# A change to a kernel

A Trainium2 kernel in raw Bass. Each change is traced through the code before it is run; then its result is given, and at the end why.

## The inputs

From the reference program:

~~~python
kernel_name = 'mk_seq_postln_d1_jaxref_r4_98ecc4'
~~~

The reference program's inputs, by name, type and shape:

~~~text
L0_attn_hidden: float32 [8, 512, 512]
L0_attn_time_decay: float32 [512]
L0_attn_time_first: float32 [512]
L0_attn_time_mix_key: float32 [1, 1, 512]
L0_attn_time_mix_value: float32 [1, 1, 512]
L0_attn_time_mix_receptance: float32 [1, 1, 512]
L0_attn_Wk: float32 [512, 512]
L0_attn_Wv: float32 [512, 512]
L0_attn_Wr: float32 [512, 512]
L0_attn_Wo: float32 [512, 512]
L0_ffn_router_w: float32 [8, 512]
L0_ffn_down_w: float32 [8, 16, 512]
L0_ffn_up_w: float32 [8, 512, 16]
~~~

## The kernel

This version passes the check below. Parts that the changes do not touch are left out, as marked.

~~~python
import math
from contextlib import ExitStack
import concourse.bass as bass
from concourse import mybir
F32 = mybir.dt.float32
F32R = mybir.dt.float32r
ALU = mybir.AluOpType
ACT = mybir.ActivationFunctionType
AX = mybir.AxisListType
NB, T, H = 8, 512, 512
C = H // 128
NT = T // 128
E, I = 8, 16
EI = E * I
HD = EI + E
U = NB * C
LAST = NB - 1
NEG = -1e38
EPS = 1e-5
NKT = 2 * C
NRW = 7
CLIP = 22.0
E_CLIP = math.exp(-CLIP)
TABLES = "natural_log_exp_and_others"
def rwkv_moe_postln(nc, x, xt, vec, wk, wv, wr, wo, dr, up, tri, out):
    with ExitStack() as ctx:
        def sb(name, shape, dt=F32):
            return ctx.enter_context(nc.sbuf_tensor(name, shape, dt))
        def bank(name):
            return ctx.enter_context(nc.psum_tensor(name, [128, 512], F32))
        def sem(name):
            return ctx.enter_context(nc.semaphore(name))
        WKH, WKL = sb("WKH", [128, C, H], F32R), sb("WKL", [128, C, H], F32R)
        WVH, WVL = sb("WVH", [128, C, H], F32R), sb("WVL", [128, C, H], F32R)
        WRH, WRL = sb("WRH", [128, C, H], F32R), sb("WRL", [128, C, H], F32R)
        WOH, WOL = sb("WOH", [128, C, H], F32R), sb("WOL", [128, C, H], F32R)
        DR = sb("DR", [128, C, HD])
        IDN = sb("IDN", [128, 128])
        TRI = sb("TRI", [128, E * E])
        VEC = sb("VEC", [128, 5, C])
        CST = sb("CST", [128, 7, C])
        sb("GAP0", [128, 48])
        XT = sb("XT", [128, C, T + 1])
        XN = [sb(f"XN{i}", [128, NT, H]) for i in range(2)]
        D = sb("D", [128, C, T])
        KT = sb("KT", [128, NKT, T])
        KH, KL = sb("KH", [128, C, T], F32R), sb("KL", [128, C, T], F32R)
        VH, VL = sb("VH", [128, C, T], F32R), sb("VL", [128, C, T], F32R)
        RH, RL = sb("RH", [128, C, T], F32R), sb("RL", [128, C, T], F32R)
        M = sb("M", [128, T + 1])
        sb("GAP1", [128, 8])
        EX = sb("EX", [128, 2, T])
        NUM, DEN = sb("NUM", [128, T + 1]), sb("DEN", [128, T + 1])
        NU, DQ = sb("NU", [128, T]), sb("DQ", [128, T])
        JUNK = sb("JUNK", [128, T])
        RW = sb("RW", [128, NRW, T])
        TH, TL = sb("TH", [128, C, 128], F32R), sb("TL", [128, C, 128], F32R)
        HS = [sb(f"HS{i}", [128, NT, HD]) for i in range(2)]
        GS = sb("GS", [128, 3, NT * E])
        GM = sb("GM", [128, 3, NT])
        SUM1, SQ1, LV1, RS1, NM1 = (sb(n + "1", [128, 3 * NT]) for n in ("SUM", "SQ", "LV", "RS", "NM"))
        ST, MV = sb("ST", [128, 7, 6]), sb("MV", [128, 7, 2])
        SQ2, LV2, RS2 = (sb(n + "2", [128, 3 * NT]) for n in ("SQ", "LV", "RS"))
        SUMU, NMU, ZERO = sb("SUMU", [128, 1]), sb("NMU", [128, 1]), sb("ZERO", [128, 1])
        sb("GAP2", [128, 8])
        with ExitStack() as shared:
            X1T, _, AGT, UP = (shared.enter_context(nc.sbuf_tensor(n, d, F32)) for n, d in
                               (("X1T", [128, C, T]), ("GAP3", [128, 16]), ("AGT", [128, T]), ("UP", [128, H])))
        AGL, AGH, _ = sb("AGL", [128, T], F32R), sb("AGH", [128, T], F32R), sb("X1U", [128, 2, T])
        sb("GAP4", [128, 16])
        UPH, UPL = sb("UPH", [128, H], F32R), sb("UPL", [128, H], F32R)
        PK = [bank("PK0"), bank("PK1")]
        PV, PR = bank("PV"), bank("PR")
        PP, PH, PT, PU = bank("PP"), bank("PH"), bank("PT"), bank("PU")
        UPT = KT[:, 1, :]
        TD, NTD, CC, QB = (CST[:, i, :] for i in range(4))
        KEPT = CST[:, 4:7, :]
        def full(b, which, c):
            if b == 0:
                flat = [h[:, :, :].rearrange("p n h -> p (n h)")[:, 0:T] for h in (DR, *HS)]
                return ((RW[:, 2, :], flat[0], JUNK[:, :], KT[:, NKT - 1, :]), [RW[:, 3 + i, :] for i in range(C)],
                        (AGT[:, :], UP[:, :], flat[1], flat[2]))[which][c]
            if which == 2:
                return D[:, c, :]
            return KT[:, (C * (2 * (b - 1) + which) + c) % NKT, :]
        def xn_at(t):
            b, n = divmod(t, NT)
            return XT[:, n, 1:T + 1] if b == LAST else XN[b % 2][:, n, :]
        def col(t):
            b, n = divmod(t, NT)
            i = NT * (2 if b == LAST else b % 2) + n
            return slice(i, i + 1)
        STEPS = [(b, 0, NT) for b in range(LAST)] + [(LAST, 0, NT // 2), (LAST, NT // 2, NT)]
        spare = EX[:, :, :].rearrange("p a t -> p (a t)")
        def step_of(t):
            b, n = divmod(t, NT)
            return b + (b == LAST and n >= NT // 2)
        class Part:
            def __init__(self, k):
# ... lines 100 to 104 left out
                gm = spare[:, 768:780].rearrange("p (i n) -> p i n", i=3) if tail else GM
                own = KT[:, 2:4, :] if k == LAST - 1 else X1T
                s1, s2, pairs = (M, DEN, NUM) if tail else (own[:, 0, :], own[:, 1, :], own[:, 1, :])
                self.s1, self.s2 = (a[:, EI * lo:EI * hi] for a in (s1, s2))
# ... lines 109 to 114 left out
            def tiled(self, a):
                return a.rearrange("p (n h) -> p n h", n=self.n)
        PARTS = [Part(k) for k in range(len(STEPS))]
        def tail_bank(t, *banks):
            return banks[t % NT][:, :]
        def projected_at(t):
            if t // NT == LAST:
                return tail_bank(t, PP, PT, PK[0], PH)
            return (PU if t // NT == LAST - 1 and t % 2 else PP)[:, :]
        def turned_at(t):
            return tail_bank(t, PK[1], PV, PK[1], PV) if t // NT == LAST else PT[:, :]
        def x1t_at(t):
            b, n = divmod(t, NT)
            if b == LAST:
                return D[:, :, 128 * n:128 * n + 128]
            if b == 0:
                return AGT[:, :].rearrange("p (c t) -> p c t", c=C)
            return X1T[:, 2 + t % 2, :].rearrange("p (c t) -> p c t", c=C)
        def hidden_at(t):
            return ((PR, PP)[t % 2] if t // NT == LAST else PH)[:, 0:HD]
        def up_at(t):
            if t // NT == LAST:
                return tail_bank(t, PT, PK[0], PK[1], PV)
            if t // NT == LAST - 1:
                return tail_bank(t, PV, PR, PP, PU)
            return tail_bank(t, PU, PH, PK[0], PU) if t // NT == LAST - 2 else PU[:, :]
        MEASURED = [NT * (LAST - 2) + 1, NT * LAST + 2, NT * LAST + 3]
        MEASURED1 = [NT * LAST + 1, NT * LAST + 3]
        FINISHED = [NT * LAST + 2, NT * LAST + 3]
        def normalised(t):
            return t + 1 - sum(m <= t for m in FINISHED)
        def squared(t, measured):
            return t + 1 - sum(m <= t for m in measured)
        def hs_at(t):
            p = PARTS[step_of(t)]
            return p.hs[:, t - p.tiles[0], :]
        FIRST, SPLIT = NT, NT * LAST
        ODD = 3 * C
        def by_pool(n):
            return n - (n >= ODD)
        def rw_at(u):
            b, c = divmod(u, C)
            return 2 * (C - 1) - c if b % 2 else c
        def half_at(b, c):
            return C - 1 - c if b % 2 else c
        def first_mix(which, c):
            return c + 1 + C * which if which == 2 else c + 1 + 2 * which + 2 * (c >= 2)
        def halved(t):
            return min(t, SPLIT) - FIRST
        def sems(names):
            return {n: sem("s_" + n) for n in names.split()}
        q = sems("vec ws00 ws01 ws02 ws10 ws11 ws12 ws20 ws21 ws22 wo dr up tri out0 out1 out2 out3 xt0 xt1 xt2 xt3 xn0 xn1 xn2 xn3 xm0 xm1 xm2 xm3 "
                 "rh rl7 woh wol wol1 th tl cm idn etd td cc hw lwk lwv lwr z0 om y "
                 "d kt hi lo k v r kc vc rc m w rl eb ea eq den p num bb c e rr t g ln f rw "
                 "wo_ res st1 mv1 sq1 lv1 rs1 nm1 nrp tr x1t h hc gx gm gd gr gs gw gt ge gq ga gk gg "
                 "sa se sl sg sh agd agt agc up_ res2 st2 mv2 sq2 lv2 rs2 nrm2 fin fina upx upm upc uph upl upt utc agl rl1")
        block = ctx.enter_context(nc.Block())
        SLOTS = range(U)
        def tiles_of(s):
            if s < C:
                return []
            if s < C * LAST:
                return [s - C]
            return list(range(NT * (LAST - 1), NT * LAST))[2 * (s - C * LAST):2 * (s - C * LAST) + 2]
        def batch(b):
            return 0 <= b < NB
        def gated(s):
            if s == U - 1:
                return LAST - 1
            return s // C - 2 if s % C == 1 and batch(s // C - 2) else None
        @block.sync
        def _(eng):
            def load_xt(b, c):
                if b:
                    eng.wait_ge(q["kt"], 3 * C * (b - 1) + 2 * C + c + 1)
                eng.dma_start(XT[:, c, 1:T + 1], xt[b, 128 * c:128 * c + 128, :]).then_inc(q[f"xt{c}"], 16)
            def load_xn(b, n):
                if b == LAST:
                    eng.wait_ge(q["kt"], 3 * C * NB)
                    eng.dma_start(XT[:, n, 1:T + 1], x[b, 128 * n:128 * n + 128, :]).then_inc(q[f"xt{n}"], 16)
                    return
                if b >= 2:
                    eng.wait_ge(q[f"out{n}"], 16 * (b - 1))
                eng.dma_start(XN[b % 2][:, n, :], x[b, 128 * n:128 * n + 128, :])\
                   .then_inc(q[f"x{'nm'[b % 2]}{n}"], 16)
            def store(b, n):
                if NT * b + n == FINISHED[0]:
                    eng.wait_ge(q["fin"], 1)
                else:
                    eng.wait_ge(q["nrm2"], normalised(NT * b + n))
                eng.dma_start(out[b, 128 * n:128 * n + 128, :], xn_at(NT * b + n)).then_inc(q[f"out{n}"], 16)
            def load_w(dst, src, s, lo=0, hi=H):
                eng.dma_start(dst[:, :, lo:hi], src.rearrange("(c p) n -> p c n", p=128)[:, :, lo:hi])\
                   .then_inc(q[s], 16)
            eng.dma_start(VEC[:, :, :], vec).then_inc(q["vec"], 16)
            load_xt(0, 0)
            load_xt(0, 1)
            load_w(X1T, wk, "ws00", 0, 128)
            load_xt(0, 2)
            load_xt(0, 3)
# ... lines 215 to 219 left out
            for c in range(C):
                load_xt(1, c)
            eng.dma_start(TRI[:, :], tri).then_inc(q["tri"], 16)
            eng.wait_ge(q["lwk"], C)
            eng.wait_ge(q["k"], C)
            load_w(X1T, wo, "wo")
            load_w(DR, dr, "dr", 0, HD)
            eng.wait_ge(q["lwv"], C)
            eng.wait_ge(q["v"], C)
# ... lines 229 to 234 left out
            for n in range(NT):
                load_xn(1, n)
            eng.dma_start(UP[:, :], up).then_inc(q["up"], 16)
            for b in range(1, LAST):
                if b == LAST - 1:
                    eng.wait_ge(q["lo"], by_pool(3 * C * (LAST - 1) + C + 2))
                    eng.dma_start(UPT, up).then_inc(q["upt"], 16)
                if b >= 2:
                    store(b - 2, 0)
# ... lines 244 to 257 left out
            for n in range(NT):
                eng.wait_ge(q[f"out{n}"], 16 * NB)
        @block.tensor
        def _(eng):
            def whole(dst, stage, u, which):
                o = slice(128 * u, 128 * u + 128)
                eng.wait_ge(q[f"ws{which}{min(u, 2)}"], 16)
                for c in range(C):
                    if u == 0:
                        eng.wait_ge(q["kt"], first_mix(which, c))
                    last = eng.matmul(dst[:, :], stage[:, c, o], full(0, which, c), start=(c == 0), stop=(c == C - 1))
                return last
            def split(dst, weights, high, low, u, which, freed):
                b, j = divmod(u, C)
                o = slice(128 * j, 128 * j + 128)
                wh, wl = weights
                first = j == 0
                if b == 1:
                    eng.wait_ge(q["hw"], which + 1)
                    eng.wait_ge(q[("lwk", "lwv", "lwr")[which]], j + 1)
                for c in range(C):
                    if first:
                        eng.wait_ge(q["hi"], C * (3 * (b - 1) + which) + c + 1)
                    eng.matmul(dst[:, :], wh[:, c, o], high[:, c, :], start=(c == 0), stop=False)
                    eng.matmul(dst[:, :], wl[:, c, o], high[:, c, :], start=False, stop=False)
                    if first and C * (3 * (b - 1) + which) + c + 1 == ODD:
                        eng.wait_ge(q["rl1"], 1)
                    elif first:
                        eng.wait_ge(q["lo"], by_pool(C * (3 * (b - 1) + which) + c + 1))
                    last = eng.matmul(dst[:, :], wh[:, c, o], low[:, c, :], start=False, stop=(c == C - 1))
                    if j == C - 1 and c < C - 1:
                        last.then_inc(q[freed], 1)
                return last
            def key(u):
                if u >= 2:
                    eng.wait_ge(q["num"], u - 1)
                last = split(PK[u % 2], (WKH, WKL), KH, KL, u, 0, "kc") if u >= C else whole(PK[u % 2], X1T, u, 0)
                last.then_inc(q["k"], 1)
            def value(u):
                eng.wait_ge(q["c"], u)
                last = split(PV, (WVH, WVL), VH, VL, u, 1, "vc") if u >= C else whole(PV, XN[0], u, 1)
                last.then_inc(q["v"], 1)
            def rec(u):
                eng.wait_ge(q["rw"], u)
                last = split(PR, (WRH, WRL), RH, RL, u, 2, "rc") if u >= C else whole(PR, XN[1], u, 2)
                last.then_inc(q["r"], 1)
            def by_high(t, chunks, high):
                for c in chunks:
                    eng.matmul(projected_at(t), high(c), WOH[:, c, :], start=(c == 0), stop=False)
                    eng.matmul(projected_at(t), high(c), WOL[:, c, :], start=False, stop=False)
            def by_low(t, chunks, low):
                for c in chunks:
                    last = eng.matmul(projected_at(t), low(c), WOH[:, c, :], start=False, stop=(c == C - 1))
                return last
            def project(t):
                b, n = divmod(t, NT)
                if t == 0:
                    eng.wait_ge(q["wo"], 16)
                else:
                    eng.wait_ge(q["res"], t - (b == LAST - 1 and n > 0))
                if b == LAST - 1 and n == 1:
                    eng.wait_ge(q["res2"], NT * (LAST - 2))
# ... lines 320 to 334 left out
            def tokens(t):
                return slice(128 * (t % NT), 128 * (t % NT) + 128)
            def project_high(t):
                n = t % NT
                if n == 0:
                    eng.wait_ge(q["res"], NT * LAST)
                elif n == 1:
                    eng.wait_ge(q["x1t"], NT * LAST)
# ... lines 343 to 348 left out
            def project_low(t):
                eng.wait_ge(q["rl7"], C - 1)
                by_low(t, range(C - 1), lambda c: KL[:, c, tokens(t)])
            def project_rest(t):
                eng.wait_ge(q["rh"], C)
                by_high(t, range(C - 1, C), lambda c: KH[:, c, tokens(t)])
                eng.wait_ge(q["rl7"], C)
                by_low(t, range(C - 1, C), lambda c: KL[:, c, tokens(t)]).then_inc(q["wo_"], 1)
# ... lines 357 to 373 left out
            def hidden(t):
                b, n = divmod(t, NT)
                if t == 0:
                    eng.wait_ge(q["dr"], 16)
                if b == LAST and n == 0:
                    eng.wait_ge(q["rw"], U)
                elif b == LAST and n == 1:
                    eng.wait_ge(q["res"], NT * LAST + 1)
                elif b == LAST:
                    eng.wait_ge(q["hc"], t - 1)
# ... lines 384 to 390 left out
            def ffn_turn(k):
# ... lines 392 to 397 left out
                elif k == LAST - 1:
                    eng.wait_ge(q["res"], NT * LAST + 2)
                elif k == LAST - 2:
                    eng.wait_ge(q["res"], NT * LAST)
                else:
                    eng.wait_ge(q["res2"], NT * k)
# ... lines 404 to 407 left out
            def ffn_up(t):
# ... lines 409 to 423 left out
                elif b == LAST - 2 and 0 < n < NT - 1:
                    eng.wait_ge(q["res"], NT * LAST + 5 - n)
                elif LAST - 2 <= b < LAST and n:
                    eng.wait_ge(q["res2"], NT * (LAST - 2) + (1 if b == LAST - 2 else NT))
# ... lines 428 to 505 left out
            hidden(t7 + 2)
            ffn_up(t5 + 2)
            hidden(t7 + 3)
            ffn_up(t5 + 3)
            ffn_up(t6)
            ffn_turn(LAST)
            ffn_up(t6 + 1)
            ffn_up(t6 + 2)
            ffn_turn(LAST + 1)
            ffn_up(t6 + 3)
            for t in range(t7, NT * NB):
                ffn_up(t)
        @block.scalar
        def _(eng):
            eng.preload_act_table_set(TABLES)
            def act(s, *a, **k):
                eng.activation(*a, **k).then_inc(q[s], 1)
            def decay_gates(u):
                j, w, ex = u % C, PK[u % 2], EX
                eng.wait_ge(q["w"], u + 1)
                if u:
                    eng.wait_ge(q["num"], u)
                    eng.wait_ge(q["bb"], u)
                    eng.wait_ge(q["e"], u)
                if u == 0:
                    eng.wait_ge(q["cc"], 2)
                act("rl", ex[:, 0, :], w[:, :], ACT.Relu, scale=-1.0)
                act("rl", ex[:, 1, :], w[:, :], ACT.Relu, bias=QB[:, j:j + 1], scale=-1.0)
                act("rl", w[:, :], w[:, :], ACT.Relu)
            def decay_exps(u):
                w, ex = PK[u % 2], EX
                eng.wait_ge(q["rl"], 3 * u + 1)
                act("eb", ex[:, 0, :], ex[:, 0, :], ACT.Exp, scale=-1.0)
                eng.wait_ge(q["rl"], 3 * u + 3)
                act("ea", w[:, :], w[:, :], ACT.Exp, scale=-1.0)
                act("eq", ex[:, 1, :], ex[:, 1, :], ACT.Exp, bias=CLIP, scale=-1.0)
            def receptance(u):
                eng.wait_ge(q["r"], u + 1)
                act("rr", PR[:, :], PR[:, :], ACT.Relu, bias=CLIP)
                eng.wait_ge(q["rr"], u + 1)
                act("t", PR[:, :], PR[:, :], ACT.Exp, scale=-1.0)
            def log_g(u):
                eng.wait_ge(q["g"], u + 1)
                act("ln", PR[:, :], PR[:, :], ACT.Ln, scale=math.exp(CLIP))
            def factor(u):
                eng.wait_ge(q["ln"], u + 1)
                act("f", PR[:, :], PR[:, :], ACT.Exp, scale=-1.0)
            def highs(b, which, chunks=range(C)):
                high, done, freed = ((KH, "k", "kc"), (VH, "v", "vc"), (RH, "r", "rc"))[which]
                for c in chunks:
                    eng.wait_ge(q["kt"], C * (3 * b + which) + c + 1)
                    if b > 1 and c < C - 1:
                        eng.wait_ge(q[freed], (C - 1) * (b - 2) + c + 1)
                    elif b > 1:
                        eng.wait_ge(q[done], C * b)
                    act("hi", high[:, c, :], full(b, which, c), ACT.Copy)
            def spread(t):
                if t in MEASURED1:
                    i = MEASURED1.index(t)
                    eng.wait_ge(q["mv1"], i + 1)
                    act("lv1", LV1[:, col(t)], MV[:, 5 + i, 1:2], ACT.Ln, bias=EPS)
                else:
                    eng.wait_ge(q["res"], t + 1)
                    act("sq1", JUNK[:, :], xn_at(t), ACT.Square, bias=SUM1[:, col(t)], scale=-float(H),
                        accum_out=SQ1[:, col(t)])
                    eng.wait_ge(q["sq1"], squared(t, MEASURED1))
                    act("lv1", LV1[:, col(t)], SQ1[:, col(t)], ACT.Ln, bias=EPS, scale=float(H) ** -3)
                eng.wait_ge(q["lv1"], t + 1)
                act("rs1", RS1[:, col(t)], LV1[:, col(t)], ACT.Exp, scale=-0.5)
            def spread2(t, n=1):
                cols = slice(col(t).start, col(t).start + n)
                if t in MEASURED:
                    i = MEASURED.index(t)
                    eng.wait_ge(q["mv2"], i + n)
                    eng.activation(LV2[:, cols], MV[:, i:i + n, 1], ACT.Ln, bias=EPS).then_inc(q["lv2"], n)
                else:
                    for u in range(t, t + n):
                        eng.wait_ge(q["res2"], u + 1)
                        act("sq2", JUNK[:, :] if u == t else KT[:, 0, :], xn_at(u), ACT.Square, accum_out=SQ2[:, col(u)])
                    eng.wait_ge(q["sq2"], squared(t + n - 1, MEASURED))
                    eng.activation(LV2[:, cols], SQ2[:, cols], ACT.Ln, bias=EPS, scale=1.0 / H).then_inc(q["lv2"], n)
                eng.wait_ge(q["lv2"], t + n)
                eng.activation(RS2[:, cols], LV2[:, cols], ACT.Exp, scale=-0.5).then_inc(q["rs2"], n)
            def square2(t, junk):
                eng.wait_ge(q["res2"], t + 1)
                act("sq2", junk, xn_at(t), ACT.Square, accum_out=SQ2[:, col(t)])
            def root2(t, n):
                cols = slice(col(t).start, col(t).start + n)
                eng.wait_ge(q["sq2"], squared(t + n - 1, MEASURED))
                eng.activation(LV2[:, cols], SQ2[:, cols], ACT.Ln, bias=EPS, scale=1.0 / H).then_inc(q["lv2"], n)
                eng.wait_ge(q["lv2"], t + n)
                eng.activation(RS2[:, cols], LV2[:, cols], ACT.Exp, scale=-0.5).then_inc(q["rs2"], n)
            def turned(t):
                eng.wait_ge(q["tr"], t + 1)
                if t == NT * LAST:
                    eng.wait_ge(q["lo"], by_pool(3 * C * LAST))
                elif t == FIRST:
                    eng.wait_ge(q["wol"], 1)
                    eng.wait_ge(q["wol1"], 1)
                elif t and t < FIRST:
                    eng.wait_ge(q["h"], t)
                elif FIRST + 2 <= t < NT * LAST:
                    eng.wait_ge(q["h"], t - 1)
                act("x1t", x1t_at(t), turned_at(t).rearrange("p (c t) -> p c t", c=C), ACT.Copy)
            def halve(t):
                b, n = divmod(t, NT)
                eng.wait_ge(q["rw"], C * (b + 1))
                eng.wait_ge(q["wo_"], t)
                i = NRW - C if b % 2 else 0
                act("th", TH[:, :, :], RW[:, i:i + C, 128 * n:128 * n + 128], ACT.Copy)
            def last_highs(*chunks):
                for c in chunks:
                    eng.wait_ge(q["k"], U)
                    eng.wait_ge(q["rw"], C * LAST + c + 1)
                    act("rh", KH[:, c, :], RW[:, rw_at(C * LAST + c), :], ACT.Copy)
            def hidden_copy(t):
                eng.wait_ge(q["h"], t + 1)
                act("hc", hs_at(t), hidden_at(t), ACT.Copy)
            def ffn_in(k):
                p = PARTS[k]
                eng.wait_ge(q["hc"], p.tiles[-1] + 1)
                eng.wait_ge(q["agd"], min(k, LAST))
                if k < LAST - 1:
                    eng.wait_ge(q["up_"], NT * k)
                elif k == LAST - 1:
                    eng.wait_ge(q["lo"], by_pool(3 * C * LAST))
                act("sa", p.tiled(p.s1), p.hs[:, :, 0:EI], ACT.Relu, bias=CLIP)
                eng.wait_ge(q["gd"], k + 1)
                act("gx", p.gs[0], p.gs[0], ACT.Exp)
                eng.wait_ge(q["sa"], k + 1)
                act("se", p.s1, p.s1, ACT.Exp, scale=-1.0)
                eng.wait_ge(q["se"], k + 1)
                act("sl", p.s1, p.s1, ACT.Ln, bias=1.0, scale=math.exp(CLIP))
                eng.wait_ge(q["sl"], k + 1)
                act("sg", p.s1, p.s1, ACT.Exp, scale=-1.0)
            def ffn_out(k):
                p = PARTS[k]
                eng.wait_ge(q["agt"], k + 1)
                if k < LAST - 1:
                    eng.wait_ge(q["up_"], NT * k)
                elif k == LAST - 1:
                    eng.wait_ge(q["rw"], U)
                act("agc", p.agt, p.turned_at, ACT.Copy)
            eng.wait_ge(q["vec"], 16)
            act("etd", NTD, VEC[:, 0, :], ACT.Exp)
            def high_weights(i):
                stage, high = ((X1T, WKH), (XN[0], WVH), (XN[1], WRH))[i]
                for n in range(3):
                    eng.wait_ge(q[f"ws{i}{n}"], 16)
                act("hw", high[:, :, :], stage[:, :, :], ACT.Copy)
            def shifted(which, c):
                if which == 0:
                    eng.wait_ge(q[f"xt{c}"], 16)
                act("y", full(0, which, c), XT[:, c, 0:T], ACT.Copy, scale=KEPT[:, which, c:c + 1])
            eng.wait_ge(q["om"], 1)
            eng.wait_ge(q["cm"], 1)
            for c in (0, 1):
                shifted(0, c)
# ... lines 664 to 675 left out
            for s in SLOTS:
# ... lines 677 to 714 left out
                if s == 3:
                    highs(1, 2, range(1, 2))
                if not C - 1 <= s < C * LAST:
                    log_g(s)
                    factor(s)
# ... lines 720 to 733 left out
                if j == 3 and s < U - 1 and batch(b - 2):
                    spread2(t2 + 1)
                for t in now[:1]:
                    spread(t)
                for t in now[:1] if j < 3 and 1 < b < LAST else []:
                    halve(t + 1)
                if j == 2 and batch(b + 1):
                    highs(b + 1, 1, range(2))
                if s == C:
                    eng.wait_ge(q["wo"], 16)
                    act("woh", WOH[:, :, :], X1T[:, :, :], ACT.Copy)
                if j == 0 and batch(b - 3):
                    spread2(t3 + 3)
                if s == 3:
                    highs(1, 2, range(2, C))
                if s == 2 * C:
                    eng.wait_ge(q["up"], 16)
                    act("upx", JUNK[:, :], UP[:, :], ACT.Copy, accum_out=SUMU[:, :])
                if s == 2 * C + 1:
                    eng.wait_ge(q["upc"], 1)
                    eng.wait_ge(q["h"], NT)
                    act("uph", UPH[:, :], UP[:, :], ACT.Copy)
                for t in past[1:] if s < U - 2 else []:
                    hidden_copy(t)
                if s == U - 2:
                    last_highs(0, 1)
                    ffn_out(b - 2)
            t5, t6, t7 = (NT * (LAST - i) for i in (2, 1, 0))
            last_highs(3)
            ffn_in(LAST - 1)
            spread(t7)
            spread(t7 + 1)
            spread(t7 + 2)
            turned(t7)
            spread(t7 + 3)
            turned(t7 + 1)
            hidden_copy(t7)
            turned(t7 + 2)
            ffn_out(LAST - 1)
            hidden_copy(t7 + 1)
            ffn_in(LAST)
            turned(t7 + 3)
            hidden_copy(t7 + 2)
            square2(t5, JUNK[:, :])
            hidden_copy(t7 + 3)
            ffn_in(LAST + 1)
            root2(t5, 1)
            spread2(t5 + 1)
            square2(t5 + 2, JUNK[:, :])
            ffn_out(LAST)
            square2(t5 + 3, KT[:, 0, :])
            root2(t5 + 2, 2)
            ffn_out(LAST + 1)
            spread2(t6, 2)
            spread2(t6 + 2, 2)
            spread2(t7, 2)
            spread2(t7 + 2)
            spread2(t7 + 3)
            eng.wait_ge(q["rs2"], NT * NB)
            act("fina", xn_at(t7 + 3), xn_at(t7 + 3), ACT.Copy, scale=RS2[:, col(t7 + 3)])
            eng.wait_ge(q["fina"], 1)
            eng.dma_start(out[LAST, 128 * 3:128 * 4, :], xn_at(t7 + 3)).then_inc(q["out3"], 16)
        @block.vector
        def _(eng):
            def scan_max(u):
                j = u % C
                eng.wait_ge(q["k"], u + 1)
                eng.wait_ge(q["w"], u)
                eng.tensor_tensor_scan(M[:, 1:T + 1], TD[:, j:j + 1].to_broadcast([128, T]), PK[u % 2][:, :], NEG,
                                       ALU.add, ALU.max).then_inc(q["m"], 1)
            def lead(u):
                j, pk = u % C, PK[u % 2]
                eng.wait_ge(q["m"], u + 1)
                eng.scalar_tensor_tensor(out=pk[:, :], in0=pk[:, :], scalar=NTD[:, j:j + 1],
                                         in1=M[:, 0:T], op0=ALU.add, op1=ALU.subtract).then_inc(q["w"], 1)
            def scan_den(u):
                eng.wait_ge(q["eb"], u + 1)
                eng.wait_ge(q["ea"], u + 1)
                eng.wait_ge(q["e"], u)
                eng.tensor_tensor_scan(DEN[:, 1:T + 1], PK[u % 2][:, :], EX[:, 0, :], 0.0, ALU.mult, ALU.add)\
                   .then_inc(q["den"], 1)
            def value_kept(u):
                b = EX[:, 0, :]
                eng.wait_ge(q["v"], u + 1)
                eng.wait_ge(q["den"], u + 1)
                eng.tensor_tensor(b, b, PV[:, :], ALU.mult).then_inc(q["p"], 1)
            def value_now(u):
                eng.wait_ge(q["eq"], u + 1)
                eng.wait_ge(q["p"], u + 1)
                eng.tensor_tensor(PV[:, :], EX[:, 1, :], PV[:, :], ALU.mult).then_inc(q["bb"], 1)
            def scan_num(u):
                eng.wait_ge(q["p"], u + 1)
                eng.wait_ge(q["c"], u)
                eng.tensor_tensor_scan(NUM[:, 1:T + 1], PK[u % 2][:, :], EX[:, 0, :], 0.0, ALU.mult, ALU.add)\
                   .then_inc(q["num"], 1)
            def numerator(u):
                eng.wait_ge(q["num"], u + 1)
                eng.wait_ge(q["bb"], u + 1)
                eng.wait_ge(q["rw"], u)
                eng.tensor_tensor(NU[:, :], NUM[:, 0:T], PV[:, :], ALU.add).then_inc(q["c"], 1)
            def gate(u):
                eng.wait_ge(q["e"], u + 1)
                eng.wait_ge(q["t"], u + 1)
                eng.scalar_tensor_tensor(out=PR[:, :], in0=PR[:, :], scalar=E_CLIP, in1=DQ[:, :],
                                         op0=ALU.add, op1=ALU.mult).then_inc(q["g"], 1)
            def weigh(u):
                eng.wait_ge(q["f"], u + 1)
                eng.wait_ge(q["c"], u + 1)
                if u >= NRW:
                    over = NT * ((u - NRW) // C + 1)
                    if FIRST < over <= SPLIT:
                        eng.wait_ge(q["tl"], halved(over))
                    else:
                        eng.wait_ge(q["wo_"], over)
                eng.tensor_tensor(RW[:, rw_at(u), :], NU[:, :], PR[:, :], ALU.mult).then_inc(q["rw"], 1)
            def mix(b, which, c):
# ... lines 850 to 856 left out
                eng.scalar_tensor_tensor(out=full(b, which, c), in0=D[:, c, :], scalar=VEC[:, 2 + which, c:c + 1],
                                         in1=XT[:, c, 0:T], op0=ALU.mult, op1=ALU.add).then_inc(q["kt"], 1)
            def first_mixes(which, *chunks):
                for c in chunks:
                    eng.wait_ge(q["y"], first_mix(which, c))
                    eng.scalar_tensor_tensor(out=full(0, which, c), in0=XT[:, c, 1:T + 1], scalar=VEC[:, 2 + which, c:c + 1],
                                             in1=full(0, which, c), op0=ALU.mult, op1=ALU.add).then_inc(q["kt"], 1)
            def mixes(b, which, *chunks):
                if batch(b):
                    for c in chunks:
                        mix(b, which, c)
            def residual(t):
                b, n = divmod(t, NT)
                if b == LAST:
                    eng.wait_ge(q[f"xt{n}"], 16 * (NB + 1))
                else:
                    eng.wait_ge(q[f"x{'nm'[b % 2]}{n}"], 16 * (b // 2 + 1))
                eng.wait_ge(q["wo_"], t + 1)
                eng.scalar_tensor_tensor(out=xn_at(t), in0=projected_at(t), scalar=1.0, in1=xn_at(t), op0=ALU.mult,
                                         op1=ALU.add, accum_out=SUM1[:, col(t)]).then_inc(q["res"], 1)
            def residual2(t):
                eng.wait_ge(q["up_"], t + 1)
                eng.tensor_tensor(xn_at(t), up_at(t), xn_at(t), ALU.add).then_inc(q["res2"], 1)
            def moments(t):
                i = MEASURED1.index(t)
                eng.wait_ge(q["res"], t + 1)
                eng.bn_stats(ST[:, 5 + i, :], xn_at(t)).then_inc(q["st1"], 1)
                eng.wait_ge(q["st1"], i + 1)
                eng.bn_aggr(MV[:, 5 + i, :], ST[:, 5 + i, :]).then_inc(q["mv1"], 1)
            def finish(t):
                eng.wait_ge(q["rs2"], t + 1)
                eng.tensor_scalar(xn_at(t), xn_at(t), RS2[:, col(t)], None, ALU.mult).then_inc(q["fin"], 1)
            def moments2(t):
                i = MEASURED.index(t)
                eng.wait_ge(q["res2"], t + 1)
                eng.bn_stats(ST[:, i, :], xn_at(t)).then_inc(q["st2"], 1)
                eng.wait_ge(q["st2"], i + 1)
                eng.bn_aggr(MV[:, i, :], ST[:, i, :]).then_inc(q["mv2"], 1)
            def over(a, n):
                return a.unsqueeze(2).to_broadcast([128, n, E])
            def gate_scores(k):
                p = PARTS[k]
                eng.wait_ge(q["hc"], p.tiles[-1] + 1)
                eng.tensor_reduce(p.gm[0], p.hs[:, :, EI:HD], AX.X, ALU.max).then_inc(q["gm"], 1)
                eng.wait_ge(q["gm"], k + 1)
                eng.tensor_tensor(p.tiled(p.gs[0]), p.hs[:, :, EI:HD], over(p.gm[0], p.n), ALU.subtract)\
                   .then_inc(q["gd"], 1)
            def gate_top(k):
                p = PARTS[k]
                def pick(i):
                    return p.hs[:, :, EI:HD].unsqueeze(i).to_broadcast([128, p.n, E, E])
                gt, eq = (g.rearrange("p (n e f) -> p n e f", n=p.n, e=E) for g in (p.gt, p.eq))
                tri = TRI[:, :].rearrange("p (e f) -> p e f", e=E).unsqueeze(1).to_broadcast([128, p.n, E, E])
                if k == 0:
                    eng.wait_ge(q["tri"], 16)
                if k < LAST:
                    eng.wait_ge(q["agd"], k)
# ... lines 914 to 919 left out
                eng.wait_ge(q["ge"], k + 1)
                eng.tensor_tensor(eq, eq, tri, ALU.mult).then_inc(q["gq"], 1)
                eng.wait_ge(q["gx"], k + 1)
                eng.tensor_reduce(p.gm[1], p.tiled(p.gs[0]), AX.X, ALU.add).then_inc(q["gs"], 1)
                eng.wait_ge(q["gq"], k + 1)
                eng.wait_ge(q["gt"], k + 1)
                eng.tensor_tensor(p.gt, p.gt, p.eq, ALU.add).then_inc(q["ga"], 1)
                eng.wait_ge(q["gs"], k + 1)
                eng.reciprocal(p.gm[2], p.gm[1]).then_inc(q["gr"], 1)
                eng.wait_ge(q["ga"], k + 1)
                eng.tensor_reduce(p.tiled(p.gs[2]), gt, AX.X, ALU.add).then_inc(q["gk"], 1)
                eng.wait_ge(q["gr"], k + 1)
                eng.tensor_tensor(p.tiled(p.gs[1]), p.tiled(p.gs[0]), over(p.gm[2], p.n), ALU.mult)\
# ... lines 933 to 937 left out
            def gated_low(k):
                eng.wait_ge(q["agc"], k + 1)
                eng.tensor_tensor(AGL[:, :], PARTS[k].turned_at, AGH[:, :].bitcast(F32), ALU.subtract)\
                   .then_inc(q["agl"], 1)
            def silu_of(k):
                p = PARTS[k]
                eng.wait_ge(q["sg"], k + 1)
                eng.tensor_tensor(p.tiled(p.s1), p.tiled(p.s1), p.hs[:, :, 0:EI], ALU.mult).then_inc(q["sh"], 1)
            def silu_gated(k):
                p = PARTS[k]
                eng.wait_ge(q["sh"], k + 1)
                eng.wait_ge(q["gg"], k + 1)
                a, o = (s.rearrange("p (n i) -> p n i", i=I) for s in (p.s1, p.s2))
                eng.tensor_tensor(o, a, p.gs[2].unsqueeze(2).to_broadcast([128, p.n * E, I]), ALU.mult)\
                   .then_inc(q["agd"], 1)
# ... lines 953 to 956 left out
            eng.wait_ge(q["z0"], 4)
            eng.wait_ge(q["vec"], 16)
            eng.tensor_scalar(KEPT, VEC[:, 2:5, :], -1.0, 1.0, ALU.mult, ALU.add).then_inc(q["om"], 1)
            eng.wait_ge(q["etd"], 1)
            eng.tensor_scalar(TD, NTD, -1.0, None, ALU.mult).then_inc(q["td"], 1)
            eng.wait_ge(q["td"], 1)
            eng.tensor_tensor(CC, TD, VEC[:, 1, :], ALU.add).then_inc(q["cc"], 1)
            eng.wait_ge(q["cc"], 1)
            eng.tensor_scalar(QB, CC, -1.0, CLIP, ALU.mult, ALU.add).then_inc(q["cc"], 1)
            first_mixes(0, 0, 1)
            first_mixes(1, 0, 1)
# ... lines 968 to 1063 left out
            for n in range(NT):
                residual2(t6 + n)
            residual2(t7)
            residual2(t7 + 1)
# ... lines 1068 to 1073 left out
        def _(eng):
            def difference(b, c):
                eng.wait_ge(q[f"xt{c}"], 16 * (b + 1))
                if b >= 2:
                    n = 3 * C * (b - 2) + 2 * C + c + 1
                    eng.wait_ge(q["lo"], by_pool(n))
                    if n == ODD:
                        eng.wait_ge(q["rl1"], 1)
                eng.tensor_tensor(D[:, c, :], XT[:, c, 1:T + 1], XT[:, c, 0:T], ALU.subtract).then_inc(q["d"], 1)
            def lows(b, which, chunks=range(C)):
                hi, lo = ((KH, KL), (VH, VL), (RH, RL))[which]
                for c in chunks:
                    if C * (3 * (b - 1) + which) + c + 1 == ODD:
                        continue
                    eng.wait_ge(q["hi"], C * (3 * (b - 1) + which) + c + 1)
                    eng.tensor_tensor(lo[:, c, :], full(b, which, c), hi[:, c, :].bitcast(F32), ALU.subtract)\
                       .then_inc(q["lo"], 1)
            def silu(k):
                p = PARTS[k]
                eng.wait_ge(q["sg"], k + 1)
                eng.tensor_tensor(p.tiled(p.s1), p.tiled(p.s1), p.hs[:, :, 0:EI], ALU.mult).then_inc(q["sh"], 1)
                eng.wait_ge(q["sh"], k + 1)
                eng.wait_ge(q["gg"], k + 1)
                a, o = (s.rearrange("p (n i) -> p n i", i=I) for s in (p.s1, p.s2))
                eng.tensor_tensor(o, a, p.gs[2].unsqueeze(2).to_broadcast([128, p.n * E, I]), ALU.mult)\
                   .then_inc(q["agd"], 1)
            def low_of_tile(t):
                b, n = divmod(t, NT)
                eng.wait_ge(q["th"], halved(t + 1))
                if t > FIRST:
                    eng.wait_ge(q["wo_"], t)
                i = NRW - C if b % 2 else 0
                eng.tensor_tensor(TL[:, :, :], RW[:, i:i + C, 128 * n:128 * n + 128], TH[:, :, :].bitcast(F32),
                                  ALU.subtract).then_inc(q["tl"], 1)
            def last_lows(*chunks):
                for c in chunks:
                    eng.wait_ge(q["rh"], c + 1)
                    eng.tensor_tensor(KL[:, c, :], RW[:, rw_at(C * LAST + c), :], KH[:, c, :].bitcast(F32), ALU.subtract)\
                       .then_inc(q["rl7"], 1)
            def denominator(u):
                eng.wait_ge(q["den"], u + 1)
                eng.wait_ge(q["eq"], u + 1)
                eng.wait_ge(q["g"], u)
                eng.tensor_tensor(DQ[:, :], DEN[:, 0:T], EX[:, 1, :], ALU.add).then_inc(q["e"], 1)
            def normalise(t):
                i = MEASURED1.index(t) if t in MEASURED1 else None
                total, scale = (SUM1[:, col(t)], -1.0 / H) if i is None else (MV[:, 5 + i, 0:1], -1.0)
                eng.wait_ge(q["rs1"], t + 1)
                eng.tensor_scalar(NM1[:, col(t)], total, RS1[:, col(t)], scale, ALU.mult, ALU.mult)\
                   .then_inc(q["nm1"], 1)
                eng.wait_ge(q["nm1"], t + 1)
                eng.tensor_scalar(xn_at(t), xn_at(t), RS1[:, col(t)], NM1[:, col(t)], ALU.mult, ALU.add)\
                   .then_inc(q["nrp"], 1)
            def normalise2(t):
                eng.wait_ge(q["rs2"], t + 1)
                eng.tensor_scalar(xn_at(t), xn_at(t), RS2[:, col(t)], ZERO[:, :], ALU.mult, ALU.add)\
                   .then_inc(q["nrm2"], 1)
            eng.memset(XT[:, :, 0:1], 0.0).then_inc(q["cm"], 1)
            eng.memset(IDN[:, :], 0.0).then_inc(q["cm"], 1)
            eng.memset(ZERO[:, :], 0.0).then_inc(q["cm"], 1)
            eng.wait_ge(q["cm"], 3)
            eng.affine_select(out=IDN[:, :], in_=IDN[:, :], compare_op=ALU.not_equal, fill=1.0, base=0,
                              pattern=[[-1, 128]], channel_multiplier=1).then_inc(q["idn"], 1)
            def low_weights(i, *blocks):
                stage, high, low, done = ((X1T, WKH, WKL, "lwk"), (XN[0], WVH, WVL, "lwv"), (XN[1], WRH, WRL, "lwr"))[i]
                eng.wait_ge(q["hw"], i + 1)
                for j in blocks:
                    o = slice(128 * j, 128 * j + 128)
                    eng.tensor_tensor(low[:, :, o], stage[:, :, o], high[:, :, o].bitcast(F32), ALU.subtract)\
                       .then_inc(q[done], 1)
            for s in SLOTS:
                b, j = divmod(s, C)
                t2, t3 = NT * (b - 2), NT * (b - 3)
                now, past = tiles_of(s), tiles_of(s - 1)
                denominator(s)
                for t in now[:1] if s == U - 3 else []:
                    low_of_tile(t)
                for t in past[1:]:
                    normalise(t)
                if s == U - 1:
                    last_lows(2)
                if C <= s < 2 * C - 2:
# ... lines 1156 to 1168 left out
                if j == 0 and batch(b - 3):
                    normalise2(t3 + 2)
                if j == 2 and batch(b + 1):
                    lows(b + 1, 0)
# ... lines 1173 to 1178 left out
                if j == 3 and batch(b - 2) and s < U - 1:
                    normalise2(t2)
                if j == 3 and batch(b + 1):
                    lows(b + 1, 2)
                if gated(s) is not None and s < U - 1:
                    silu(gated(s))
                for t in now[:1] if j == 3 and b < LAST else []:
# ... lines 1186 to 1194 left out
                if j == 0 and batch(b - 3):
                    normalise2(t3 + 3)
                if j == 3 and batch(b - 2) and s < U - 1:
                    normalise2(t2 + 1)
                if s == 2 * C:
                    eng.wait_ge(q["upx"], 1)
                    eng.tensor_scalar(NMU[:, :], SUMU[:, :], -1.0 / H, None, ALU.mult).then_inc(q["upm"], 1)
                    eng.wait_ge(q["upm"], 1)
                    eng.tensor_scalar(UP[:, :], UP[:, :], NMU[:, :], None, ALU.add).then_inc(q["upc"], 1)
                if s == 2 * C + 1:
                    eng.wait_ge(q["uph"], 1)
                    eng.tensor_tensor(UPL[:, :], UP[:, :], UPH[:, :].bitcast(F32), ALU.subtract).then_inc(q["upl"], 1)
                if s == U - 3:
                    eng.wait_ge(q["upt"], 16)
                    eng.tensor_scalar(UPT, UPT, NMU[:, :], None, ALU.add).then_inc(q["utc"], 1)
                if s == U - 2:
                    last_lows(0, 1)
            t5, t6, t7 = (NT * (LAST - i) for i in (2, 1, 0))
            last_lows(3)
            for n in range(NT):
                normalise(t7 + n)
            for t in range(t5, NT * NB):
                if t not in FINISHED:
                    normalise2(t)
def kernel(L0_attn_hidden, L0_attn_time_decay, L0_attn_time_first, L0_attn_time_mix_key,
           L0_attn_time_mix_value, L0_attn_time_mix_receptance, L0_attn_Wk, L0_attn_Wv, L0_attn_Wr,
           L0_attn_Wo, L0_ffn_router_w, L0_ffn_down_w, L0_ffn_up_w):
    import numpy as np
    import concourse.bacc as bacc
    from concourse.bass_utils import run_bass_kernel_spmd
    x = np.ascontiguousarray(L0_attn_hidden)
    rows = [np.asarray(a).reshape(C, 128) for a in
            (L0_attn_time_decay, L0_attn_time_first, L0_attn_time_mix_key, L0_attn_time_mix_value,
             L0_attn_time_mix_receptance)]
    down = np.asarray(L0_ffn_down_w).reshape(EI, H)
    arrays = {
        "x": x,
        "xt": np.ascontiguousarray(x.transpose(0, 2, 1)),
        "vec": np.ascontiguousarray(np.stack(rows).transpose(2, 0, 1)),
        "wk": np.ascontiguousarray(L0_attn_Wk),
        "wv": np.ascontiguousarray(L0_attn_Wv),
        "wr": np.ascontiguousarray(L0_attn_Wr),
        "wo": np.ascontiguousarray(L0_attn_Wo),
        "dr": np.ascontiguousarray(np.concatenate([down, np.asarray(L0_ffn_router_w)]).T),
        "up": np.ascontiguousarray(np.asarray(L0_ffn_up_w).transpose(0, 2, 1).reshape(EI, H)),
        "tri": np.broadcast_to(np.tril(np.ones((E, E), np.float32), -1).reshape(1, E * E), (128, E * E)).copy(),
    }
    nc = bacc.Bacc("TRN2", target_bir_lowering=False, num_devices=1, dynamic_dma_scratch_size=8192)
    args = [nc.dram_tensor("in_" + n, a.shape, mybir.dt.from_np(a.dtype), kind="ExternalInput").ap()
            for n, a in arrays.items()]
    out = nc.dram_tensor("out_0", (NB, T, H), F32, kind="ExternalOutput").ap()
    rwkv_moe_postln(nc, *args, out)
    r = run_bass_kernel_spmd(nc, [{"in_" + n: a for n, a in arrays.items()}], core_ids=[0])
    return r.results[0]["out_0"]
~~~

## The check

Each version is built for the chip and then run in the instruction-level simulator with its race detector on. The run must end, and the outputs must be finite and agree with the reference within bounds. A version can fail by a data race, a semaphore race, a deadlock, NaN or inf, wrong values, a read of memory that it has not written, or a refusal by the build. The simulator fills memory that was never written with NaN and refuses most reads of bytes that still belong to an earlier tile.

## Change 1, to the kernel above

~~~diff
--- before.py
+++ after.py
@@ -39,7 +39,7 @@
         TRI = sb("TRI", [128, E * E])
         VEC = sb("VEC", [128, 5, C])
         CST = sb("CST", [128, 7, C])
-        sb("GAP0", [128, 48])
+        POWER = sb("POWER", [128, 48])[:, 0:2]
         XT = sb("XT", [128, C, T + 1])
         XN = [sb(f"XN{i}", [128, NT, H]) for i in range(2)]
         D = sb("D", [128, C, T])
@@ -588,13 +588,7 @@
                 eng.activation(RS2[:, cols], LV2[:, cols], ACT.Exp, scale=-0.5).then_inc(q["rs2"], n)
             def square2(t, junk):
                 eng.wait_ge(q["res2"], t + 1)
-                act("sq2", junk, xn_at(t), ACT.Square, accum_out=SQ2[:, col(t)])
-            def root2(t, n):
-                cols = slice(col(t).start, col(t).start + n)
-                eng.wait_ge(q["sq2"], squared(t + n - 1, MEASURED))
-                eng.activation(LV2[:, cols], SQ2[:, cols], ACT.Ln, bias=EPS, scale=1.0 / H).then_inc(q["lv2"], n)
-                eng.wait_ge(q["lv2"], t + n)
-                eng.activation(RS2[:, cols], LV2[:, cols], ACT.Exp, scale=-0.5).then_inc(q["rs2"], n)
+                act("sq2", junk, xn_at(t), ACT.Square, scale=float(H) ** -0.5, accum_out=SQ2[:, col(t)])
             def turned(t):
                 eng.wait_ge(q["tr"], t + 1)
                 if t == NT * LAST:
@@ -762,10 +756,8 @@
             last_highs(3)
             ffn_in(LAST - 1)
             spread(t7)
-            spread(t7 + 1)
             spread(t7 + 2)
             turned(t7)
-            spread(t7 + 3)
             turned(t7 + 1)
             hidden_copy(t7)
             turned(t7 + 2)
@@ -777,18 +769,12 @@
             square2(t5, JUNK[:, :])
             hidden_copy(t7 + 3)
             ffn_in(LAST + 1)
-            root2(t5, 1)
-            spread2(t5 + 1)
             square2(t5 + 2, JUNK[:, :])
             ffn_out(LAST)
             square2(t5 + 3, KT[:, 0, :])
-            root2(t5 + 2, 2)
             ffn_out(LAST + 1)
-            spread2(t6, 2)
-            spread2(t6 + 2, 2)
-            spread2(t7, 2)
-            spread2(t7 + 2)
-            spread2(t7 + 3)
+            for t in range(t6, t7 + 2):
+                square2(t, (JUNK[:, :], KT[:, 0, :])[t % 2])
             eng.wait_ge(q["rs2"], NT * NB)
             act("fina", xn_at(t7 + 3), xn_at(t7 + 3), ACT.Copy, scale=RS2[:, col(t7 + 3)])
             eng.wait_ge(q["fina"], 1)
@@ -1118,12 +1104,29 @@
             def normalise(t):
                 i = MEASURED1.index(t) if t in MEASURED1 else None
                 total, scale = (SUM1[:, col(t)], -1.0 / H) if i is None else (MV[:, 5 + i, 0:1], -1.0)
+                if i is not None:
+                    eng.wait_ge(q["mv1"], i + 1)
+                    eng.tensor_scalar(LV1[:, col(t)], MV[:, 5 + i, 1:2], EPS, None, ALU.add).then_inc(q["lv1"], 1)
+                    eng.wait_ge(q["lv1"], t + 1)
+                    eng.tensor_tensor(RS1[:, col(t)], LV1[:, col(t)], POWER[:, 0:1], ALU.pow).then_inc(q["rs1"], 1)
                 eng.wait_ge(q["rs1"], t + 1)
                 eng.tensor_scalar(NM1[:, col(t)], total, RS1[:, col(t)], scale, ALU.mult, ALU.mult)\
                    .then_inc(q["nm1"], 1)
                 eng.wait_ge(q["nm1"], t + 1)
                 eng.tensor_scalar(xn_at(t), xn_at(t), RS1[:, col(t)], NM1[:, col(t)], ALU.mult, ALU.add)\
                    .then_inc(q["nrp"], 1)
+            def root2(t, n):
+                cols = slice(col(t).start, col(t).start + n)
+                if t in MEASURED:
+                    i = MEASURED.index(t)
+                    eng.wait_ge(q["mv2"], i + n)
+                    spread = MV[:, i:i + n, 1]
+                else:
+                    eng.wait_ge(q["sq2"], squared(t + n - 1, MEASURED))
+                    spread = SQ2[:, cols]
+                eng.tensor_scalar(LV2[:, cols], spread, EPS, None, ALU.add).then_inc(q["lv2"], n)
+                eng.wait_ge(q["lv2"], t + n)
+                eng.tensor_tensor(RS2[:, cols], LV2[:, cols], POWER[:, 0:n], ALU.pow).then_inc(q["rs2"], n)
             def normalise2(t):
                 eng.wait_ge(q["rs2"], t + 1)
                 eng.tensor_scalar(xn_at(t), xn_at(t), RS2[:, col(t)], ZERO[:, :], ALU.mult, ALU.add)\
@@ -1131,7 +1134,8 @@
             eng.memset(XT[:, :, 0:1], 0.0).then_inc(q["cm"], 1)
             eng.memset(IDN[:, :], 0.0).then_inc(q["cm"], 1)
             eng.memset(ZERO[:, :], 0.0).then_inc(q["cm"], 1)
-            eng.wait_ge(q["cm"], 3)
+            eng.memset(POWER, -0.5).then_inc(q["cm"], 1)
+            eng.wait_ge(q["cm"], 4)
             eng.affine_select(out=IDN[:, :], in_=IDN[:, :], compare_op=ALU.not_equal, fill=1.0, base=0,
                               pattern=[[-1, 128]], channel_multiplier=1).then_inc(q["idn"], 1)
             def low_weights(i, *blocks):
@@ -1213,9 +1217,16 @@
             last_lows(3)
             for n in range(NT):
                 normalise(t7 + n)
-            for t in range(t5, NT * NB):
-                if t not in FINISHED:
-                    normalise2(t)
+            root2(t5, 1)
+            normalise2(t5)
+            root2(t5 + 1, 1)
+            normalise2(t5 + 1)
+            for t in (t5 + 2, t6, t6 + 2, t7):
+                root2(t, 2)
+                normalise2(t)
+                normalise2(t + 1)
+            root2(t7 + 2, 1)
+            root2(t7 + 3, 1)
 def kernel(L0_attn_hidden, L0_attn_time_decay, L0_attn_time_first, L0_attn_time_mix_key,
            L0_attn_time_mix_value, L0_attn_time_mix_receptance, L0_attn_Wk, L0_attn_Wv, L0_attn_Wr,
            L0_attn_Wo, L0_ffn_router_w, L0_ffn_down_w, L0_ffn_up_w):
~~~

### Trace

1. The hunks in order.
   - `GAP0` becomes `POWER`, a 2-column view of the same 48-column SBUF tensor. Size and layout are unchanged.
   - ScalarE `square2` gains `scale=float(H) ** -0.5`; ScalarE `root2` is removed.
   - ScalarE tail: `spread(t7 + 1)` and `spread(t7 + 3)` are removed.
   - ScalarE tail: all `root2` and `spread2` calls are removed. A loop `square2(t, ...)` over t6..t7+1 is added, using JUNK and `KT[:, 0, :]` alternately.
   - GpSimd `normalise` computes LV1 and RS1 itself for tiles in `MEASURED1`, incrementing `lv1` and `rs1`. A GpSimd `root2` writes LV2 and RS2, incrementing `lv2` and `rs2`.
   - GpSimd memsets POWER; the wait on `cm` goes from 3 to 4.
   - GpSimd tail: `root2` and `normalise2` are interleaved.

2. Constants: NT = 4, LAST = 7, so t5 = 20, t6 = 24, t7 = 28. `MEASURED` = [21, 30, 31], `MEASURED1` = [29, 31], `FINISHED` = [30, 31].

3. Is POWER written before use? `eng.memset(POWER, -0.5)` increments `cm`, and the same queue then waits `cm >= 4`. All four increments come from GpSimd memsets, so 4 requires every one. ScalarE's printed wait on `cm` is for 1; it precedes readers of XT column 0, whose memset is issued first, as before. Reads use `POWER[:, 0:1]` and `POWER[:, 0:n]` with n at most 2, inside the 2 columns written.

4. Is the arithmetic right? Square of x·H^-0.5 summed over a row is mean(x²), so SQ2 + EPS raised to -0.5 equals the old exp(-0.5·ln(SQ2/H + EPS)). For measured tiles, MV column 1 is the variance, plus EPS, to -0.5. The values agree. Whether GpSimd accepts `ALU.pow` in `tensor_tensor`, the Trainium skill does not say; the operands are all SBUF, which that engine can reach.

5. Do the `sq2` counts hold? `squared(20)` = 21 and square2(20) is the 21st increment. `squared(23)` = 24 − 1 = 23: tiles 0..20 give 21, tiles 22 and 23 give 23. The loop covers 24..29, ending at 29, and `squared(29)` = 30 − 1 = 29. All `sq2` increments come from ScalarE.

6. Do two engines mix on `lv2` and `rs2`? In the printed slot loop, ScalarE's `spread2` is guarded so that batch 5 is not reached: `j == 3 and s < U - 1 and batch(b - 2)` excludes s = 31, and `j == 0` at b = 7 serves batch 4. ScalarE thus supplies tiles 0..19, 20 increments. GpSimd then adds its own: `root2(20, 1)` raises `lv2` by 1 and waits for 21. That value needs all 20 ScalarE increments plus the GpSimd one, so nothing else can stand in. The rest rise in GpSimd order: 22, 24, 26, 28, 30, 31, 32. `rs2` is alike, and `fina` waits for 32 = NT·NB. This pair holds.

7. Do two engines mix on `lv1` and `rs1`? ScalarE still runs `spread(t7)` and `spread(t7 + 2)`; GpSimd now handles 29 and 31. ScalarE gives `lv1` 28 increments for tiles 0..27, then the 29th in `spread(28)`, followed by its wait for 29. `spread(30)` waits `res >= 31`, squares, waits `sq1 >= squared(30)` = 31 − 1 = 30 (met by 28 + tiles 28 and 30), and issues the Ln that increments `lv1`. Nothing on this path waits for any GpSimd work on tile 29. ScalarE then waits `lv1 >= 31`.

8. GpSimd in `normalise(29)` waits `mv1 >= 1`, issues the add that writes `LV1[:, col(29)]` and increments `lv1`, then waits `q["lv1"], t + 1` = 30, and reads that column in the pow. At this point `lv1` is 29 from tiles 0..28. The 30th increment may be GpSimd's add or ScalarE's Ln of tile 30. If the Ln lands first, the wait for 30 passes while the add is still in flight.

9. Is there an order closing this? GpSimd waits `mv1`, made by the vector `moments(29)`, which needs `res >= 30`. ScalarE's Ln needs `res >= 31`. Those make neither increment follow the other. `normalise(28)` ahead of it on GpSimd needs only `rs1 >= 29`, and no printed ScalarE line between its `spread(28)` and `spread(30)` depends on `normalise(29)`. So the wait at 30 can be met by either increment. Nor does queue order save the read: the Trainium skill's GPSIMD page says completion of an instruction gates what waits on its semaphore and does not hold back the next instruction. That same page's caution concerns other cores' partitions, and here each partition is its own, but the ambiguous wait remains.

10. `rs1` has the same shape. ScalarE's Exp of tile 30 waits `lv1 >= 31`, which needs both Ln(30) and the GpSimd add of 29, but not the pow. GpSimd's pow for 29 increments `rs1`, then the wait for `rs1 >= 30` precedes the read of `RS1[:, col(29)]`. Exp(30) can supply the 30th increment first. Tile 31 is last: `lv1 >= 32` and `rs1 >= 32` need every increment, so those are sound.

11. Deadlock? ScalarE at `lv1 >= 31` depends on GpSimd reaching `normalise(29)`, which needs `rs1 >= 29` from `spread(28)` (already issued) and `mv1`, on which ScalarE formerly waited earlier in `spread(29)`. No cycle appears in printed lines.

12. Junk writes: the six squares reuse JUNK and `KT[:, 0, :]` with no `sq2` wait between, and the removed `root2` and `spread2` calls held those waits. All are on ScalarE, whose queue is strict FIFO, with one other square between two writes of the same buffer, and nothing reads them. A detector could still object, but this is weaker. SQ2 columns are distinct.

13. Stores and finishing: `store` of tile 30 waits `fin`, and `finish` waits `rs2 >= 31`, supplied by `root2(30, 1)`. `normalise2` covers 20..29, matching `FINISHED`.

14. Weighing: space, values and liveness hold. The waits at `lv1 >= 30` and `rs1 >= 30` can each be satisfied by a ScalarE increment instead of GpSimd's own, with nothing ordering them. The `lv1` one is met first. The forecast is a semaphore race there.

Verdict before the run: it fails with a semaphore race (chance of passing: 8 in 100).

### Result

The version failed with a semaphore race.

~~~text
SemaphoreRace: Activation (I-4214) increments semaphore 182:s_lv1 from 30 to 31 and is not ordered after Pool (I-6570)'s wait for it >= 30, which can be met by Pool (I-6568) (incremented it to 30) and also by this update: on hardware the wait may pass after either.
~~~

## Why change 1 failed

Another version passed the same check. Against the failing version (the hunks that bear on the fault; 2 others are left out):

~~~diff
--- before.py
+++ after.py
@@ -163,7 +163,7 @@
             return min(t, SPLIT) - FIRST
         def sems(names):
             return {n: sem("s_" + n) for n in names.split()}
-        q = sems("vec ws00 ws01 ws02 ws10 ws11 ws12 ws20 ws21 ws22 wo dr up tri out0 out1 out2 out3 xt0 xt1 xt2 xt3 xn0 xn1 xn2 xn3 xm0 xm1 xm2 xm3 "
+        q = sems("lvp rsp vec ws00 ws01 ws02 ws10 ws11 ws12 ws20 ws21 ws22 wo dr up tri out0 out1 out2 out3 xt0 xt1 xt2 xt3 xn0 xn1 xn2 xn3 xm0 xm1 xm2 xm3 "
                  "rh rl7 woh wol wol1 th tl cm idn etd td cc hw lwk lwv lwr z0 om y "
                  "d kt hi lo k v r kc vc rc m w rl eb ea eq den p num bb c e rr t g ln f rw "
                  "wo_ res st1 mv1 sq1 lv1 rs1 nm1 nrp tr x1t h hc gx gm gd gr gs gw gt ge gq ga gk gg "
@@ -560,17 +560,12 @@
                         eng.wait_ge(q[done], C * b)
                     act("hi", high[:, c, :], full(b, which, c), ACT.Copy)
             def spread(t):
-                if t in MEASURED1:
-                    i = MEASURED1.index(t)
-                    eng.wait_ge(q["mv1"], i + 1)
-                    act("lv1", LV1[:, col(t)], MV[:, 5 + i, 1:2], ACT.Ln, bias=EPS)
-                else:
-                    eng.wait_ge(q["res"], t + 1)
-                    act("sq1", JUNK[:, :], xn_at(t), ACT.Square, bias=SUM1[:, col(t)], scale=-float(H),
-                        accum_out=SQ1[:, col(t)])
-                    eng.wait_ge(q["sq1"], squared(t, MEASURED1))
-                    act("lv1", LV1[:, col(t)], SQ1[:, col(t)], ACT.Ln, bias=EPS, scale=float(H) ** -3)
-                eng.wait_ge(q["lv1"], t + 1)
+                eng.wait_ge(q["res"], t + 1)
+                act("sq1", JUNK[:, :], xn_at(t), ACT.Square, bias=SUM1[:, col(t)], scale=-float(H),
+                    accum_out=SQ1[:, col(t)])
+                eng.wait_ge(q["sq1"], squared(t, MEASURED1))
+                act("lv1", LV1[:, col(t)], SQ1[:, col(t)], ACT.Ln, bias=EPS, scale=float(H) ** -3)
+                eng.wait_ge(q["lv1"], squared(t, MEASURED1))
                 act("rs1", RS1[:, col(t)], LV1[:, col(t)], ACT.Exp, scale=-0.5)
             def spread2(t, n=1):
                 cols = slice(col(t).start, col(t).start + n)
@@ -1106,10 +1103,12 @@
                 total, scale = (SUM1[:, col(t)], -1.0 / H) if i is None else (MV[:, 5 + i, 0:1], -1.0)
                 if i is not None:
                     eng.wait_ge(q["mv1"], i + 1)
-                    eng.tensor_scalar(LV1[:, col(t)], MV[:, 5 + i, 1:2], EPS, None, ALU.add).then_inc(q["lv1"], 1)
-                    eng.wait_ge(q["lv1"], t + 1)
-                    eng.tensor_tensor(RS1[:, col(t)], LV1[:, col(t)], POWER[:, 0:1], ALU.pow).then_inc(q["rs1"], 1)
-                eng.wait_ge(q["rs1"], t + 1)
+                    eng.tensor_scalar(LV1[:, col(t)], MV[:, 5 + i, 1:2], EPS, None, ALU.add).then_inc(q["lvp"], 1)
+                    eng.wait_ge(q["lvp"], i + 1)
+                    eng.tensor_tensor(RS1[:, col(t)], LV1[:, col(t)], POWER[:, 0:1], ALU.pow).then_inc(q["rsp"], 1)
+                    eng.wait_ge(q["rsp"], i + 1)
+                else:
+                    eng.wait_ge(q["rs1"], squared(t, MEASURED1))
                 eng.tensor_scalar(NM1[:, col(t)], total, RS1[:, col(t)], scale, ALU.mult, ALU.mult)\
                    .then_inc(q["nm1"], 1)
                 eng.wait_ge(q["nm1"], t + 1)
~~~

The rule, taken from the message, is that a wait must not be satisfiable by an increment that it did not count and that is ordered neither after the wait nor after the increments that the wait counted. After the change, `lv1` has two producers. ScalarE raises it to 29 through tile 28. GpSimd's `normalise(29)` then issues `tensor_scalar(LV1[:, col(t)], ...).then_inc(q["lv1"], 1)` and waits `q["lv1"], t + 1`, which is 30. ScalarE's `spread(30)` no longer has `spread(29)` before it, and its Ln increments `lv1` once `res` reaches 31 and `sq1` 30. Either can be the 30th. I-6568 is likely the Pool add, I-6570 the pow and I-4214 the Ln of tile 30.

In the passing kernel every `lv1` and `rs1` increment came from ScalarE, in tile order, with a wait between.

The repair gives GpSimd its own `lvp` and `rsp`, counted by `i + 1`, and makes ScalarE's wait on `lv1` and GpSimd's wait on `rs1` count to `squared(t, MEASURED1)`. Each of these four counters then has one producer. This cures the fault. The two hunks left out are not judged here.

Harm on a chip is unclear. If the Ln came first, the pow could start before the add's completion was signalled. Both work on the same partitions and core, and the Trainium skill warns of a different core's writes. Not run.

The trace in hindsight. The forecast was right. Steps 8 and 9 decided it: `normalise(29)`'s wait for 30 can be met by the add or by the Ln of tile 30, exactly the pair of engines in the message. Recounted, `squared(30)` is 31 − 1 = 30 and the ScalarE total through tile 28 is 29, as written. Steps 9 and 11 rested partly on left-out lines; the message settles the missing order. Step 6 also used a slot loop that is partly left out. The `rs1` twin in step 10 was not reported; the passing version lacks it, since `rsp` replaces it. Step 12's doubt was not settled here: the message names only the race on `lv1`, and two hunks of the passing version are not printed. The pass settles for the checker that `ALU.pow` is accepted.

To carry over. When part of a counted semaphore's increments moves to a second engine, check for each wait whether an increment from the first engine can reach the count early; if one can, give each producer its own counter.
